# Retiming the routing inversion and the expert pipeline: spot marks split between two engines, paired weight-load semaphores, a moved store wait, and a new PE and ACT issue order

A Trainium2 kernel in raw Bass, reviewed for correctness before it was run.

## The reference

~~~python
import numpy as np
import jax
import jax.numpy as jnp
def _softmax(x, axis=-1):
    return jax.nn.softmax(x, axis=axis)
def _gelu(x):
    return jax.nn.gelu(x, approximate=True)
def _silu(x):
    return jax.nn.silu(x)
def _sigmoid(x):
    return jax.nn.sigmoid(x)
def _layernorm(x, axis=-1, eps=1e-05):
    m = jnp.mean(x, axis=axis, keepdims=True)
    v = jnp.var(x, axis=axis, keepdims=True)
    return (x - m) / jnp.sqrt(v + eps)
def _scatter_add(tgt, idx, src, axis=0):
    return tgt.at[idx].add(src)
def _segment_sum(src, seg, n):
    return jax.ops.segment_sum(src, seg, n)
kernel_name = 'mk_seq_postln_d1_jaxref_r8_ce12b5'
def setup_inputs(seed: int=0):
    np.random.seed(seed)
    _w = jnp.asarray
    def _L0_attn_setup():
        import jax, jax.numpy as jnp
        import numpy as np
        LN_EPS = 1e-05
        DENOM_EPS = 1e-06
        NUM_HEADS = 16
        def _layer_norm(x, gamma, beta):
            mu = jnp.mean(x, axis=-1, keepdims=True)
            var = jnp.mean(jnp.square(x - mu), axis=-1, keepdims=True)
            return (x - mu) * jax.lax.rsqrt(var + LN_EPS) * gamma + beta
        key = jax.random.key(seed)
        k1, k2, k3 = jax.random.split(key, 3)
        B, L, D = (4, 512, 128)
        x = jax.random.normal(k1, (B, L, D), dtype=jnp.float32)
        gamma = jnp.ones((D,), dtype=jnp.float32)
        beta = jnp.zeros((D,), dtype=jnp.float32)
        Wqkv = jax.random.normal(k2, (D, 3 * D), dtype=jnp.float32) / np.sqrt(D)
        Wout = jax.random.normal(k3, (D, D), dtype=jnp.float32) / np.sqrt(D)
        return {'x': x, 'gamma': gamma, 'beta': beta, 'Wqkv': Wqkv, 'Wout': Wout}
    _L0_attn_in = _L0_attn_setup()
    def _L0_ffn_setup():
        import jax, jax.numpy as jnp
        import numpy as np
        B, S, D, E, F = (2, 256, 128, 14, 256)
        key = jax.random.key(seed)
        k = jax.random.split(key, 4)
        h = jax.random.normal(k[0], (B, S, D), dtype=jnp.float32)
        router_w = jax.random.normal(k[1], (D, E), dtype=jnp.float32) * 0.02
        w1 = jax.random.uniform(k[2], (E, D, F), dtype=jnp.float32, minval=-1.0, maxval=1.0) * float(np.sqrt(6.0 / D))
        w2 = jax.random.uniform(k[3], (E, F, D), dtype=jnp.float32, minval=-1.0, maxval=1.0) * float(np.sqrt(6.0 / F))
        b1 = jnp.zeros((E, F), dtype=jnp.float32)
        b2 = jnp.zeros((E, D), dtype=jnp.float32)
        return {'h': h, 'router_w': router_w, 'w1': w1, 'b1': b1, 'w2': w2, 'b2': b2}
    _L0_ffn_in = _L0_ffn_setup()
    _d = {'L0_attn_x': _L0_attn_in['x'], 'L0_attn_gamma': _L0_attn_in['gamma'], 'L0_attn_beta': _L0_attn_in['beta'], 'L0_attn_Wqkv': _L0_attn_in['Wqkv'], 'L0_attn_Wout': _L0_attn_in['Wout'], 'L0_ffn_router_w': _L0_ffn_in['router_w'], 'L0_ffn_w1': _L0_ffn_in['w1'], 'L0_ffn_b1': _L0_ffn_in['b1'], 'L0_ffn_w2': _L0_ffn_in['w2'], 'L0_ffn_b2': _L0_ffn_in['b2']}
    _x0 = _d['L0_attn_x']
    _d['L0_attn_x'] = jax.random.normal(jax.random.fold_in(jax.random.key(seed), 1), (2, 1024, 128), dtype=_x0.dtype)
    del _x0
    return _d
def reference(L0_attn_x, L0_attn_gamma, L0_attn_beta, L0_attn_Wqkv, L0_attn_Wout, L0_ffn_router_w, L0_ffn_w1, L0_ffn_b1, L0_ffn_w2, L0_ffn_b2):
    def _L0_attn_ref(x, gamma, beta, Wqkv, Wout):
        import jax, jax.numpy as jnp
        import numpy as np
        LN_EPS = 1e-05
        DENOM_EPS = 1e-06
        NUM_HEADS = 16
        def _layer_norm(x, gamma, beta):
            mu = jnp.mean(x, axis=-1, keepdims=True)
            var = jnp.mean(jnp.square(x - mu), axis=-1, keepdims=True)
            return (x - mu) * jax.lax.rsqrt(var + LN_EPS) * gamma + beta
        B, L, D = x.shape
        H = NUM_HEADS
        HD = D // H
        residual = x
        xn = _layer_norm(x, gamma, beta)
        qkv = (xn @ Wqkv).reshape(B, L, 3, H, HD)
        qkv = jnp.transpose(qkv, (2, 0, 3, 1, 4))
        q, k, v = (qkv[0], qkv[1], qkv[2])
        q = jax.nn.elu(q) + 1.0
        k = jax.nn.elu(k) + 1.0
        kv = jnp.einsum('bhld,bhle->bhde', k, v)
        qkv_out = jnp.einsum('bhld,bhde->bhle', q, kv)
        denom = jnp.einsum('bhld,bhd->bhl', q, k.sum(axis=2)) + DENOM_EPS
        out = qkv_out / denom[..., None]
        out = jnp.transpose(out, (0, 2, 1, 3)).reshape(B, L, D)
        return residual + out @ Wout
    def _L0_ffn_ref(h, router_w, w1, b1, w2, b2):
        import jax, jax.numpy as jnp
        import numpy as np
        B, S, D, E, F = (2, 256, 128, 14, 256)
        Bb, Ss, Dd = h.shape
        x = h.reshape(-1, Dd)
        logits = x @ router_w
        assignments = jnp.argmax(logits, axis=-1)
        probs = jax.nn.softmax(logits, axis=-1)
        weights = jnp.take_along_axis(probs, assignments[:, None], axis=1)[:, 0]
        hid = jnp.einsum('nd,edf->nef', x, w1) + b1
        hid = jax.nn.gelu(hid, approximate=False)
        all_out = jnp.einsum('nef,efd->ned', hid, w2) + b2
        sel = jnp.take_along_axis(all_out, assignments[:, None, None], axis=1)[:, 0, :]
        moe_out = (sel * weights[:, None]).reshape(Bb, Ss, Dd)
        return moe_out
    x = L0_attn_x
    x = _layernorm(x + _L0_attn_ref(x, L0_attn_gamma, L0_attn_beta, L0_attn_Wqkv, L0_attn_Wout), axis=-1)
    x = _layernorm(x + _L0_ffn_ref(x, L0_ffn_router_w, L0_ffn_w1, L0_ffn_b1, L0_ffn_w2, L0_ffn_b2), axis=-1)
    return x
_drawn_inputs = setup_inputs
def setup_inputs(seed=0):
    import zlib
    import numpy as np
    out = dict(_drawn_inputs(seed))
    spreads = {'L0_attn_gamma': (1.0, 0.6),
     'L0_attn_beta': (0.0, 0.1),
     'L0_ffn_b1': (0.0, 0.784),
     'L0_ffn_b2': (0.0, 0.769)}
    factors = {}
    for name, (base, spread) in spreads.items():
        noise = np.random.default_rng([zlib.crc32(name.encode()), seed]).standard_normal(out[name].shape)
        drawn = base * np.exp(spread * noise) if base else spread * noise
        out[name] = jnp.asarray(drawn.astype(out[name].dtype))
    for name, factor in factors.items():
        out[name] = (out[name] * factor).astype(out[name].dtype)
    return out
~~~

## The kernel before

This version passed the check below.

Parts that the change does not touch are left out, as marked.

~~~python
from contextlib import ExitStack
import concourse.bass as bass
from concourse import mybir
F32 = mybir.dt.float32
BF16 = mybir.dt.bfloat16
F16 = mybir.dt.float16
I32 = mybir.dt.int32
ALU = mybir.AluOpType
ACT = mybir.ActivationFunctionType
AX = mybir.AxisListType.X
P = 128
D = 128
H, HD = 16, 8
E, F = 14, 256
B, S = 2, 1024
NT = B * S // P
C = 4
NC = NT // C
CB = NC // B
JB = S // P
FC = F // P
ROW = D + 1
WB = F + FC
LN_EPS = 1e-5
DENOM_EPS = 1e-6
U = 4
NP = NT + E - 1
TE = NT + 1
DL = D + E
NPAIR = 2
PT = NT // NPAIR
ROOT_D = D ** -0.5
EPS_PARTS = [(0, 9.98377799987793e-07), (32, 1.622538547962904e-09), (64, -3.3928415632544784e-13)]
GROUPS = [(0, 1), (1, 2), (2, 4), (4, 6), (6, 8), (8, 11), (11, 14), (14, 16)]
POWERS = 6
POWER_BEFORE = {0: 1, 1: 2, 3: 3, 4: 4, 6: 5}
SHIFT_AFTER = {15: 1, 17: 2, 20: 3, 22: 4, 24: 5}
APPLY_AFTER = {16: [1], 18: [2], 19: [3], 21: [4], 22: [5], 23: [6], 24: [7], 25: [8], 26: [9], 27: [10],
               28: [11, 12, 13, 14, 15]}
MAGIC = float(0x5F3759DF)
SHARE_ROW = ROW + 1
X1_ACT = [4, 6, 8, 12]
X1_POOL = [0, 2, 4, 4]
KNOWN = "count() gives the number of experts that begin at or before a step, at most E - 1"
def done_after(j):
    return j - (E - 1) if 0 <= j - (E - 1) < NT else None
def group_of(t):
    return [start <= t < end for start, end in GROUPS].index(True)
def build(nc, x, gamma, beta, wqkv, wout, router_w, w1, b1, w2, b2, out):
    with ExitStack() as ctx:
        def sb(name, shape, dt=F32):
            return ctx.enter_context(nc.sbuf_tensor(name, shape, dt))
        def ps(name, shape):
            return ctx.enter_context(nc.psum_tensor(name, shape, F32))
        def sem(name):
            return ctx.enter_context(nc.semaphore(name))
        x1_rows = nc.dram_tensor("x1_rows", [B * S, ROW], F32, kind="Internal").ap()
        out_rows = out.rearrange("b s d -> (b s) d")
        ident = sb("ident", [P, P])
# ... lines 60 to 135 left out
        top = sb("top", [P, NT])
        is_top = sb("is_top", [P, PT, E])
        ranked = sb("ranked", [P, PT, E])
        first = sb("first", [P, NT])
        chosen = sb("chosen", [P, NT, E], BF16)
        lower = sb("lower", [P, NT, E], BF16)
        below = sb("below", [P, NT, E])
        scaled = sb("scaled", [P, NT, E])
        e_exp = sb("e_exp", [P, NT, E])
        e_sum = sb("e_sum", [P, NT])
        place_m = sb("place_m", [P, NT, E])
        place_i = sb("place_i", [P, NT], I32)
        tile_i = sb("tile_i", [P, NT], I32)
        spot = sb("spot", [P, NT])
        in_tile = sb("in_tile", [P, NT, NT])
        ids = sb("ids", [P, NT, NT], F16)
        at_spot = sb("at_spot", [P, NT, P], BF16)
        source = sb("source", [P, NT], I32)
        begin_i = sb("begin_i", [P, E], I32)
        begun = sb("begun", [P, E])
        count = sb("count", [P, 1])
        step_row = sb("step_row", [1, 64], I32)
        after_b = sb("after_b", [P, NT, E + 1])
        owner = sb("owner", [P, NT, E])
        share = sb("share", [P, NT, SHARE_ROW])
        acc = sb("acc", [P, NT, ROW])
        xs_t = sb("xs_t", [P, NT, P])
        hid = sb("hid", [P, U, FC, P])
        res = k_parts[:, 0:NT, :]
        st3 = sb("st3", [P, NT, 6])
# ... lines 166 to 217 left out
        ve3_ok, rstd3_ok, shift3_ok = sem("ve3_ok"), sem("rstd3_ok"), sem("shift3_ok")
        mv_ok, std_ok, neg2m_ok, shift_ok, x_ones = sem("mv_ok"), sem("std_ok"), sem("neg2m_ok"), sem("shift_ok"), sem("x_ones")
        xn0_ok, xn_ok = sem("xn0_ok"), sem("xn_ok")
        xt_ps, xt_ok = sem("xt_ps"), sem("xt_ok")
# ... lines 222 to 226 left out
        sum_ps, sum_ok, ks_ok = sem("sum_ps"), sem("sum_ok"), sem("ks_ok")
        at_ps, at_ok, kvt_ps, kvt_ok = sem("at_ps"), sem("at_ok"), sem("kvt_ps"), sem("kvt_ok")
        m_ps, m_ok = sem("m_ps"), sem("m_ok")
        den_ps, rden_ok, wide_ok, rt_ps, qs_ok = sem("den_ps"), sem("rden_ok"), sem("wide_ok"), sem("rt_ps"), sem("qs_ok")
        wo_ps, pre_ok, lg_ok = sem("wo_ps"), sem("pre_ok"), sem("lg_ok")
        x1_ok, x1p_ok = sem("x1_ok"), sem("x1p_ok")
        under_ok = sem("under_ok")
        chosen_ok, lower_ok = sem("chosen_ok"), sem("lower_ok")
        below_ok, eexp_ok = sem("below_ok"), sem("eexp_ok")
        weight_ok = sem("weight_ok")
        rk_ps, tile_ok, in_tile_ok, ids_ok, spot_ok = (sem("rk_ps"), sem("tile_ok"), sem("in_tile_ok"), sem("ids_ok"),
                                                       sem("spot_ok"))
        src_ps, source_ok = sem("src_ps"), sem("source_ok")
        count_ok, row_ps, steps_ok = sem("count_ok"), sem("row_ps"), sem("steps_ok")
        x1_out = sem("x1_out")
        acc_in = [sem(f"acc_in{t}") for t in range(NT)]
        share_ok = sem("share_ok")
        px_ps, px_ok = sem("px_ps"), sem("px_ok")
        h_ps, hid_ok, y_ps, y_free = sem("h_ps"), sem("hid_ok"), sem("y_ps"), sem("y_free")
        y_ok, y0_ok, st3_ok, mv3_ok = sem("y_ok"), sem("y0_ok"), sem("st3_ok"), sem("mv3_ok")
        w1_cur_in = [sem(f"w1_cur_in{j}") for j in range(NP)]
        out_in = sem("out_in")
        block = ctx.enter_context(nc.Block())
        N_CONSTS = 8
        (P_IDENT0, P_IDENT, P_CEN, P_EXPONENT, P_HM0, P_HM1, P_HEAD, P_BLOCKS, P_BEF0, P_BEFORE,
         P_PRIO, P_STEP, P_SLOT, P_COL, P_TOKENS) = range(1, 16)
        def experts(engine):
            return nc.values_load_multi_w_load_instructions(step_row[0:1, 0:NP], engines=[engine.engine],
                                                            min_val=0, max_val=E - 1,
                                                            skip_runtime_bounds_check_because=KNOWN)[1]
        def tiles(engine):
            return nc.values_load_multi_w_load_instructions(step_row[0:1, 32:32 + NP], engines=[engine.engine],
                                                            min_val=0, max_val=NT - 1,
                                                            skip_runtime_bounds_check_because=KNOWN)[1]
        def tile_of(j, e):
            return nc.s_assert_within(j - e[j], max(0, j - (E - 1)), min(j, NT - 1),
                                      skip_runtime_bounds_check_because=KNOWN)
        @block.sync
        def _(sp):
# ... lines 266 to 273 left out
            sp.dma_start(wo_sb[:], wout).then_inc(wout_in, 16)
            for c in range(NC):
                sp.wait_ge(x_in[c], 16)
            sp.wait_ge(wqkv_in, 16)
            sp.wait_ge(rw_in, 16)
            sp.dma_start(w1_sb[:, :, 0:F], w1.rearrange("e d f -> d e f")).then_inc(w1_in, 16)
            sp.dma_start(w2_sb[:], w2.rearrange("e (c f) d -> f e c d", f=P)).then_inc(w2_in, 16)
            sp.wait_ge(b2_split, 1)
            sp.wait_ge(b2k_zero, 1)
            for i in range(3):
                sp.dma_start(b2_k[i:i + 1, :], b2_part[:, i, :]).then_inc(b2k_in, 16)
            def store_x1(c):
                b, h = c // CB, c % CB
                sp.wait_ge(x1_ok, X1_ACT[c])
                if X1_POOL[c]:
                    sp.wait_ge(x1p_ok, X1_POOL[c])
                sp.wait_ge(weight_ok, c // CB + 1)
                dst = x1_rows.rearrange("(b p j) d -> b p j d", b=B, j=JB)[b][:, C * h:C * h + C, :]
                sp.dma_start(dst, rows[:, C * c:C * c + C, :]).then_inc(x1_out, 16)
            def load_w1(j):
                sp.dma_start(w1_cur[:, j, :],
                             w1_sb[:, bass.ds(e[j], 1), :].rearrange("p a n -> p (a n)")).then_inc(w1_cur_in[j], 16)
            for c in range(NC):
                store_x1(c)
            sp.wait_ge(w1_in, 16)
            sp.wait_ge(b1_ok, 1)
            sp.wait_ge(steps_ok, 1)
            e = experts(sp)
            for j in range(NP):
                load_w1(j)
            sp.wait_ge(out_in, 16 * NT)
        @block.gpsimd
        def _(pool):
            pool.memset(ones[:], 1.0).then_inc(filler_ok, 1)
# ... lines 308 to 312 left out
            pool.wait_ge(pool_c, P_IDENT)
            pool.tensor_scalar(cen_r[:, 0:D], ident[:], -1.0 / D, None, ALU.add).then_inc(pool_c, 1)
            pool.memset(exponent[:], -0.5).then_inc(pool_c, 1)
            pool.memset(head_mask[:], 1.0).then_inc(pool_c, 1)
# ... lines 317 to 329 left out
            def norm1(c):
                pool.wait_ge(x_in[c], 16)
                pool.wait_ge(shift_ok, 1)
                for t in range(C * c, C * c + C):
                    pool.tensor_scalar(xn[:, t, 0:D], x_sb[:, t, :], rstd[:, t:t + 1], shift[:, t:t + 1],
                                       ALU.mult, ALU.add).then_inc(xn_ok, 1)
            def spread(c):
                o = slice(C * c, C * c + C)
                pool.wait_ge(rstd_ok, c + 1)
                pool.tensor_tensor(std[:, o], ve[:, o], rstd[:, o], ALU.mult).then_inc(std_ok, 1)
            def key_bias():
                pool.wait_ge(bk_all_ok, 1)
# ... lines 342 to 353 left out
            def means():
                pool.wait_ge(mv_ok, NC)
                pool.tensor_scalar(neg2m[:], mv[:, :, 0], -2.0, None, ALU.mult).then_inc(neg2m_ok, 1)
                pool.tensor_scalar(neg2m_s[:], mv[:, :, 0], -2.0 * ROOT_D, None, ALU.mult).then_inc(neg2m_ok, 1)
            def token_ids():
                pool.wait_ge(in_tile_ok, 1)
                pool.tensor_tensor(ids[:], in_tile[:], token_no[:].unsqueeze(2).to_broadcast([P, NT, NT]),
                                   ALU.mult).then_inc(ids_ok, 1)
            def split_b2():
                pool.wait_ge(b2_in, 16)
# ... lines 364 to 378 left out
            def rstd_2(c):
                o = slice(C * c, C * c + C)
                pool.wait_ge(var2_ok, C * c + C)
                pool.tensor_scalar(ve2[:, o], var2[:, o], LN_EPS, None, ALU.add).then_inc(ve2_ok, 1)
                pool.wait_ge(ve2_ok, c + 1)
                power(rstd2[:, o], ve2[:, o], rstd2_ok)
                pool.wait_ge(rstd2_ok, c + 1)
                pool.tensor_tensor(shift2[:, o], neg2m[:, o], rstd2[:, o], ALU.mult).then_inc(shift2_ok, 1)
            def soften(p):
                o = slice(PT * p, PT * p + PT)
                pool.wait_ge(under_ok, p + 1)
                pool.wait_ge(rstd2_ok, CB * p + CB)
                pool.tensor_tensor(scaled[:, o, :], below[:, o, :], rstd2[:, o].unsqueeze(2).to_broadcast([P, PT, E]),
                                   ALU.mult).then_inc(below_ok, 1)
            def x1(c):
                pool.wait_ge(shift2_ok, c + 1)
                for t in range(C * c, C * c + 2):
                    pool.tensor_scalar(rows[:, t, 0:D], pre[:, t, :], rstd2[:, t:t + 1], shift2[:, t:t + 1],
                                       ALU.mult, ALU.add).then_inc(x1p_ok, 1)
            pool.memset(xn[:, :, D:D + 1], 1.0).then_inc(x_ones, 1)
            pool.memset(bk_k[:], 0.0).then_inc(bk_s, 1)
            pool.memset(before[:], 1.0).then_inc(pool_c, 1)
# ... lines 401 to 422 left out
            split_b2()
            first_biases()
            rstd_2(0)
            rstd_2(1)
            soften(0)
            x1(1)
            rstd_2(2)
            rstd_2(3)
            soften(1)
            x1(2)
            token_ids()
            last_token = pool.to_reg(B * S - 1)
            pool.wait_ge(x1_out, 16 * NC)
            pool.wait_ge(source_ok, 1)
            for t in range(NT):
                if t >= 4:
                    pool.wait_ge(px_ok, t - 3)
                pool.indirect_dma_start(acc[:, t, :], None, x1_rows,
                                        bass.IndirectOffsetOnAxis(ap=source[:, t:t + 1], axis=0),
                                        bounds_check=last_token, oob_is_err=False).then_inc(acc_in[t], 16)
            def power_of(g):
                start, end = GROUPS[g]
                pool.wait_ge(ve3_ok, g + 1)
                power(rstd3[:, start:end], ve3[:, start:end], rstd3_ok)
            def apply_first():
                pool.wait_ge(rstd3_ok, 1)
                pool.tensor_scalar(res[:, 0, :], acc[:, 0, 0:D], mv3[:, 0, 0:1], rstd3[:, 0:1],
                                   ALU.subtract, ALU.mult).then_inc(y0_ok, 1)
            def store(t):
                if t == 0:
                    pool.wait_ge(y0_ok, 1)
                else:
                    pool.wait_ge(y_ok, t)
                pool.indirect_dma_start(out_rows, bass.IndirectOffsetOnAxis(ap=source[:, t:t + 1], axis=0),
                                        res[:, t, :], None, bounds_check=last_token,
                                        oob_is_err=False).then_inc(out_in, 16)
# ... lines 459 to 465 left out
        def _(act):
# ... lines 467 to 500 left out
            def q(c):
                o = slice(c * C * P, (c + 1) * C * P)
                act.wait_ge(q_ps, c + 1)
                if c == 0:
                    act.wait_ge(bias_ok, 2)
                act.activation(q_exp[:, o], ps_q[:], ACT.Exp, bias=bq[:]).then_inc(q_act, 1)
                act.activation(q_pos[:, o], ps_q[:], ACT.Relu, bias=bq[:]).then_inc(q_act, 1)
            def k(c):
                o = slice(C * c, C * c + C)
                act.wait_ge(k_ps, c + 1)
                act.activation(k_exp[:, o, :], k_of(c)[:, :, 0:D], ACT.Exp).then_inc(k_act, 1)
                act.activation(k_pos[:, o, :], k_of(c)[:, :, 0:D], ACT.Relu).then_inc(k_act, 1)
            def sums(b):
                act.wait_ge(sum_ps, b + 1)
# ... lines 515 to 528 left out
            def squares(c, tiles=range(C)):
                act.wait_ge(pre_ok, c + 1)
                act.wait_ge(neg2m_ok, 2)
                for t in tiles:
                    t += C * c
                    act.activation(rows[:, t, 0:D], pre[:, t, :], ACT.Square, bias=neg2m_s[:, t:t + 1], scale=ROOT_D,
                                   accum_out=var2[:, t:t + 1]).then_inc(var2_ok, 1)
            def eexp(p):
                o = slice(PT * p, PT * p + PT)
                act.wait_ge(below_ok, p + 1)
                act.activation(e_exp[:, o, :], scaled[:, o, :], ACT.Exp).then_inc(eexp_ok, 1)
            def x1(c, tiles=range(C)):
                act.wait_ge(shift2_ok, c + 1)
                for t in tiles:
                    t += C * c
                    act.activation(rows[:, t, 0:D], pre[:, t, :], ACT.Identity, bias=shift2[:, t:t + 1],
                                   scale=rstd2[:, t:t + 1]).then_inc(x1_ok, 1)
            act.preload_act_table(ACT.Exp)
            vectors()
            scale_weight(0, wk_r[:, 0:D], wqkv_sb[:, D:2 * D])
            key_bias()
            router_centred()
            scale_weight(1, wqv_g[:, 0, :], wqkv_sb[:, 0:D])
            xt(0)
            router_weights()
            biases()
            xt(1)
            q(0)
            k(0)
            k(1)
# ... lines 559 to 577 left out
            heads_out(1)
            widen(3)
            squares(1, range(2, C))
            x1(0)
            squares(2)
            eexp(0)
            squares(3)
            x1(1, range(2, C))
            x1(2, range(2, C))
            x1(3, range(0, 2))
            eexp(1)
            x1(3, range(2, C))
            def tile_t(t):
                act.wait_ge(px_ps, t + 1)
                act.copy(xs_t[:, t, :], ps_xt[t % 2]).then_inc(px_ok, 1)
            def gelu(j, k):
                act.wait_ge(h_ps, j + 1)
                for c in range(FC):
                    act.activation(hid[:, k, c, :], ps_h[j % 2][:, c, :], ACT.Gelu,
                                   bias=w1_cur[:, j, F + c:F + c + 1]).then_inc(hid_ok, 1)
            def apply(t):
                act.wait_ge(shift3_ok, group_of(t))
                act.activation(res[:, t, :], acc[:, t, 0:D], ACT.Identity, bias=shift3[:, t:t + 1],
                               scale=rstd3[:, t:t + 1]).then_inc(y_ok, 1)
            act.preload_act_table(ACT.Gelu)
            tile_t(0)
            gelu(0, 0)
            tile_t(1)
            tile_t(2)
            for j in range(NP):
                if j + 1 < NP:
                    gelu(j + 1, (j + 1) % U)
                if j + 3 < NT:
                    tile_t(j + 3)
                for t in APPLY_AFTER.get(j, ()):
                    apply(t)
        @block.vector
        def _(dve):
            links = [0]
            def link(ins):
                links[0] += 1
                ins.then_inc(dve_s, 1)
                dve.wait_ge(dve_s, links[0])
            def step(ins):
                links[0] += 1
                ins.then_inc(dve_s, 1)
                return links[0]
            def after(n):
                dve.wait_ge(dve_s, n)
            def constants():
                dve.wait_ge(pool_c, P_TOKENS)
                dve.tensor_copy(prio[:], prio_i[:]).then_inc(consts_ok, 1)
                dve.tensor_copy(slot_no[:], slot_i[:]).then_inc(consts_ok, 1)
                dve.tensor_copy(col_no[:], col_i[:]).then_inc(consts_ok, 1)
                dve.tensor_copy(token_no[:], token_i[:]).then_inc(consts_ok, 1)
                dve.tensor_scalar(far[:], step_i[:], float(NT - 1), float(4 * NT), ALU.is_ge,
                                  ALU.mult).then_inc(consts_ok, 1)
                dve.memset(after_b[:, :, E:E + 1], 0.0).then_inc(consts_ok, 1)
                dve.wait_ge(consts_ok, N_CONSTS - 2)
                dve.tensor_tensor(step_e[:], far[:], step_i[:], ALU.add).then_inc(consts_ok, 1)
                dve.wait_ge(consts_ok, N_CONSTS - 1)
                dve.tensor_scalar(reach[:], step_e[:], float(P), float(P - 1), ALU.mult, ALU.add).then_inc(consts_ok, 1)
                dve.wait_ge(consts_ok, N_CONSTS)
            def apply1(c):
                dve.wait_ge(rstd_ok, c + 1)
                for t in range(C * c, C * c + C):
                    dve.tensor_scalar(xn[:, t, 0:D], x_sb[:, t, :], mv[:, t, 0:1], rstd[:, t:t + 1],
                                      ALU.subtract, ALU.mult).then_inc(xn0_ok, 1)
            def shift1(c):
                o = slice(C * c, C * c + C)
                dve.wait_ge(rstd_ok, c + 1)
                dve.scalar_tensor_tensor(out=shift[:, o], in0=mv[:, o, 0], scalar=-1.0, in1=rstd[:, o],
                                         op0=ALU.mult, op1=ALU.mult).then_inc(shift_ok, 1)
            def eps_parts():
                dve.memset(eps_k[:], 0.0).then_inc(eps_zero, 1)
# ... lines 653 to 659 left out
            def stats1(c):
# ... lines 661 to 669 left out
                dve.tensor_scalar(ve[:, C * c:C * c + C], mv[:, C * c:C * c + C, 1], LN_EPS, None,
                                  ALU.add).then_inc(ve_ok, 1)
            def elu_q(c):
                o = slice(c * C * P, (c + 1) * C * P)
                dve.wait_ge(q_act, 2 * c + 2)
                dve.scalar_tensor_tensor(out=q_t[:, C * c:C * c + C, :].rearrange("p i n -> p (i n)"), in0=q_exp[:, o],
                                         scalar=1.0, in1=q_pos[:, o], op0=ALU.min, op1=ALU.add).then_inc(q_ok, 1)
            def elu_k(c):
                o = slice(C * c, C * c + C)
                dve.wait_ge(k_act, 2 * c + 2)
                dve.scalar_tensor_tensor(out=k_sb[:, o, :], in0=k_exp[:, o, :], scalar=1.0, in1=k_pos[:, o, :],
                                         op0=ALU.min, op1=ALU.add).then_inc(k_ok, 1)
            def logits_x(c):
                o = slice(C * c, C * c + C)
                dve.wait_ge(k_act, 2 * c + 2)
                dve.wait_ge(std_ok, c + 1)
                dve.scalar_tensor_tensor(out=from_x[:, o, :], in0=k_of(c)[:, :, D:DL], scalar=2.0,
                                         in1=std[:, o].unsqueeze(2).to_broadcast([P, C, E]),
                                         op0=ALU.mult, op1=ALU.mult).then_inc(from_x_ok, 1)
            def key_sums(b):
                dve.wait_ge(sum_ok, b + 1)
                dve.wait_ge(pool_c, P_BLOCKS)
                dve.tensor_scalar(ks_w[:, b, :], blocks[:].rearrange("p h e -> p (h e)"), a_sb[:, b, D:D + 1], None,
                                  ALU.mult).then_inc(ks_ok, 1)
            def own_heads(b):
                dve.wait_ge(kvt_ps, b + 1)
                dve.tensor_tensor(kv_t[:, b, :], ps_kvt, blocks[:].rearrange("p h e -> p (h e)"),
                                  ALU.mult).then_inc(kvt_ok, 1)
            def denominators(c):
                dve.wait_ge(den_ps, c + 1)
                dve.reciprocal(rden[:, C * c:C * c + C, :].rearrange("p i h -> p (i h)"),
                               r_of(c).rearrange("p (a e) -> p a e", e=HD)[:, :, 0]).then_inc(rden_ok, 1)
            def divide(c):
                o = slice(C * c, C * c + C)
                dve.wait_ge(rt_ps, c + 1)
                dve.tensor_tensor(qs_t[:, o, :].rearrange("p i n -> p (i n)"), q_t[:, o, :].rearrange("p i n -> p (i n)"),
                                  r_of(c), ALU.mult).then_inc(qs_ok, 1)
            def attended(c):
                o = slice(C * c, C * c + C)
                dve.wait_ge(wo_ps, c + 1)
                dve.tensor_tensor(lg[:, o, :], o_of(c)[:, :, D:DL], from_x[:, o, :], ALU.add).then_inc(lg_ok, 1)
                dve.scalar_tensor_tensor(out=pre[:, o, :], in0=x_sb[:, o, :], scalar=2.0, in1=o_of(c)[:, :, 0:D],
                                         op0=ALU.mult, op1=ALU.add).then_inc(pre_ok, 1)
            def route_top(p):
                o = slice(PT * p, PT * p + PT)
# ... lines 715 to 718 left out
                link(dve.tensor_tensor(is_top[:], lg[:, o, :], top_b, ALU.is_equal))
                link(dve.tensor_tensor(ranked[:], is_top[:], prio_b, ALU.mult))
                link(dve.tensor_reduce(first[:, o], ranked[:], AX, ALU.max))
            def route_marks(p):
                o = slice(PT * p, PT * p + PT)
                prio_b = prio[:].unsqueeze(1).to_broadcast([P, PT, E])
                top_b = top[:, o].unsqueeze(2).to_broadcast([P, PT, E])
                first_b = first[:, o].unsqueeze(2).to_broadcast([P, PT, E])
                dve.tensor_tensor(lower[:, o, :], first_b, prio_b, ALU.is_gt).then_inc(lower_ok, 1)
                dve.tensor_tensor(chosen[:, o, :], prio_b, first_b, ALU.is_equal).then_inc(chosen_ok, 1)
                dve.tensor_tensor(below[:, o, :], lg[:, o, :], top_b, ALU.subtract).then_inc(under_ok, 1)
            def weigh(p):
                o = slice(PT * p, PT * p + PT)
                dve.wait_ge(eexp_ok, p + 1)
                link(dve.tensor_reduce(e_sum[:, o], e_exp[:, o, :], AX, ALU.add))
                dve.reciprocal(rows[:, o, D], e_sum[:, o]).then_inc(weight_ok, 1)
            def place():
                link(dve.tensor_tensor(place_m[:], ps_rank[:, 0:NT, :], chosen[:], ALU.mult))
                with nc.allow_low_precision(reason="places are whole numbers below 2**24"):
                    link(dve.tensor_reduce(place_i[:], place_m[:], AX, ALU.add))
                dve.tensor_scalar(tile_i[:], place_i[:], 7, None, ALU.logical_shift_right).then_inc(tile_ok, 1)
                dve.wait_ge(tile_ok, 1)
                link(dve.scalar_tensor_tensor(out=spot[:], in0=tile_i[:], scalar=float(-P), in1=place_i[:],
                                              op0=ALU.mult, op1=ALU.add))
                dve.tensor_tensor(in_tile[:], col_i[:, 0:NT].unsqueeze(1).to_broadcast([P, NT, NT]),
                                  tile_i[:].unsqueeze(2).to_broadcast([P, NT, NT]), ALU.is_equal).then_inc(in_tile_ok, 1)
                for t in range(NT):
                    dve.tensor_scalar(at_spot[:, t, :], col_no[:], spot[:, t:t + 1], None,
                                      ALU.is_equal).then_inc(spot_ok, 1)
                    if t == 1:
                        weigh(1)
                    if t == 3:
                        step_experts()
            def steps():
                dve.wait_ge(rk_ps, NPAIR)
                link(dve.tensor_tensor(begun[:, 1:E], ps_rank[:, NT, 1:E], reach[:, 1:E], ALU.is_le))
                dve.tensor_reduce(count[:], begun[:, 1:E], AX, ALU.add).then_inc(count_ok, 1)
            def step_experts():
                dve.wait_ge(row_ps, 1)
                dve.tensor_copy(step_row[:, 0:32], ps_row).then_inc(steps_ok, 1)
                dve.tensor_tensor(step_row[:, 32:64], col_no[0:1, 0:32], ps_row, ALU.subtract).then_inc(steps_ok, 1)
            def begins():
                link(dve.tensor_copy(begin_i[:], ps_rank[:, NT, :]))
            def sources():
                dve.wait_ge(src_ps, 1)
                dve.tensor_copy(source[:], ps_src).then_inc(source_ok, 1)
            def owned():
                link(dve.tensor_tensor(after_b[:, :, 0:E], begin_i[:].unsqueeze(1).to_broadcast([P, NT, E]),
                                       slot_no[:].unsqueeze(2).to_broadcast([P, NT, E]), ALU.is_le))
                link(dve.tensor_tensor(owner[:], after_b[:, :, 0:E], after_b[:, :, 1:E + 1], ALU.subtract))
            eps_parts()
            stats1(0)
            stats1(1)
            apply1(0)
            apply1(1)
            stats1(2)
            stats1(3)
# ... lines 776 to 818 left out
            def weighted(t):
                dve.wait_ge(acc_in[t], 16)
                dve.tensor_scalar(share[:, t, 0:E], owner[:, t, :], acc[:, t, D:D + 1], None,
                                  ALU.mult).then_inc(share_ok, 1)
            def add(j):
                tile = acc[:, bass.ds(t_of[j], 1), 0:D].rearrange("p a d -> p (a d)")
                dve.wait_ge(share_ok, min(j, NT - 1) + 1)
# ... lines 826 to 828 left out
                dve.scalar_tensor_tensor(out=tile, in0=ps_y[j % 2],
                                         scalar=share[:].rearrange("p t e -> p (t e)")[:, bass.ds(t_of[j] * ROW + j, 1)],
                                         in1=tile, op0=ALU.mult, op1=ALU.add).then_inc(y_free, 1)
            def root(g):
                o = slice(*GROUPS[g])
# ... lines 834 to 842 left out
            def shift_3(g):
# ... lines 844 to 848 left out
                dve.scalar_tensor_tensor(out=shift3[:, start:end], in0=mv3[:, start:end, 0], scalar=-1.0,
                                         in1=rstd3[:, start:end], op0=ALU.mult, op1=ALU.mult).then_inc(shift3_ok, 1)
            for j in range(NP):
                if j < NT:
# ... lines 853 to 860 left out
                for g, (start, end) in enumerate(GROUPS):
                    if t == end - 1:
                        dve.wait_ge(mv3_ok, end)
                        dve.tensor_scalar(ve3[:, start:end], mv3[:, start:end, 1], LN_EPS, None,
                                          ALU.add).then_inc(ve3_ok, 1)
                        if g >= POWERS:
                            shift_3(g)
# ... lines 868 to 870 left out
        def _(pe):
# ... lines 872 to 929 left out
            def sum_k(c):
                if c == 0:
                    pe.wait_ge(x_ones, 1)
                    pe.wait_ge(wor_ok, 1)
                elif c == CB:
# ... lines 935 to 954 left out
            def den_eps(c):
# ... lines 956 to 958 left out
                elif c == 1:
                    pe.wait_ge(xt_ok, NC)
                else:
                    pe.wait_ge(qs_ok, c - 1)
# ... lines 963 to 974 left out
            def attend(c):
                pe.wait_ge(qs_ok, c + 1)
                pe.wait_ge(m_ok, c // CB + 1)
                if c < 2:
                    pe.wait_ge(k_act, 2 * NC)
                    pe.wait_ge(from_x_ok, NC)
                else:
                    pe.wait_ge(pre_ok, c - 1)
                    pe.wait_ge(lg_ok, c - 1)
                for i in range(C):
                    last = mm(o_of(c)[:, i, 0:DL], qs_t[:, C * c + i, :], m_sb[:, c // CB, :])
                last.then_inc(wo_ps, 1)
            def ranks(p):
                pe.wait_ge(lower_ok, p + 1)
                pe.wait_ge(chosen_ok, p + 1)
                if p == 0:
                    pe.wait_ge(pool_c, P_BEFORE)
                    pe.wait_ge(q_act, 2 * NC)
                for t in range(PT * p, PT * p + PT):
                    mm(ps_rank, ones[:], lower[:, t:t + 1, :].to_broadcast([P, TE, E]), t == 0, False)
                    if t + 1 < NT:
                        mm(ps_rank[:, t + 1:NT, :], ones[:], chosen[:, t:t + 1, :].to_broadcast([P, NT - 1 - t, E]),
                           False, False)
                mm(ps_rank[:, PT * p:PT * p + PT, :], before[:], chosen[:, PT * p:PT * p + PT, :],
                   False, p == NPAIR - 1).then_inc(rk_ps, 1)
            def invert():
                pe.wait_ge(ids_ok, 1)
                pe.wait_ge(m_ok, B)
                for t in range(NT):
                    pe.wait_ge(spot_ok, t + 1)
                    last = mm(ps_src, at_spot[:, t, :], ids[:, t, :], t == 0, t == NT - 1)
                last.then_inc(src_ps, 1)
            def keep_busy(bank, n):
                for i in range(n):
                    mm(bank, ones[:], nothing[:])
            idle_k = ps_k[:, 2, 0:240]
            idle_r = ps_r[:, 0:240]
            pe.wait_ge(filler_ok, 2)
            keep_busy(idle_k, 34)
            pe.wait_ge(pool_c, P_IDENT)
            pe.wait_ge(vec_in, 48)
            pe.transpose(ps_vec, vec_rows[:], ident[0:E * FC + 2, 0:E * FC + 2]).then_inc(vec_ps, 1)
# ... lines 1017 to 1060 left out
            ranks(0)
            keep_busy(idle_r, 6)
            ranks(1)
            keep_busy(idle_r, 6)
            pe.wait_ge(count_ok, 1)
            mm(ps_row, count[:], ident[:, 0:32]).then_inc(row_ps, 1)
            keep_busy(idle_r, 6)
            invert()
            def turn(t):
                pe.wait_ge(acc_in[t], 16)
                if t >= 2:
                    pe.wait_ge(px_ok, t - 1)
                pe.transpose(ps_xt[t % 2], acc[:, t, 0:D], ident[:]).then_inc(px_ps, 1)
            def hidden(j):
                pe.wait_ge(px_ok, min(j, NT - 1) + 1)
                pe.wait_ge(w1_cur_in[j], 16)
                tile = xs_t[:, bass.ds(tile_of(j, e), 1), :].rearrange("p a n -> p (a n)")
                for c in range(FC):
                    last = mm(ps_h[j % 2][:, c, :], w1_cur[:, j, c * P:(c + 1) * P], tile)
                last.then_inc(h_ps, 1)
            def output(j):
                pe.wait_ge(hid_ok, 2 * j + 2)
                if j >= 2:
                    pe.wait_ge(y_free, j - 1)
                for c in range(FC):
                    mm(ps_y[j % 2], hid[:, j % U, c, :], w2_sb[:, bass.ds(e[j], 1), c, :].rearrange("p a n -> p (a n)"),
                       c == 0, False)
                mm(ps_y[j % 2], ones[:], b2_k[:, bass.ds(e[j] * D, D)], False, True).then_inc(y_ps, 1)
            pe.wait_ge(steps_ok, 1)
            e = experts(pe)
            pe.wait_ge(w2_in, 16)
            pe.wait_ge(b2k_in, 48)
            keep_busy(idle_r, 18)
            turn(0)
            hidden(0)
            turn(1)
            turn(2)
            for j in range(NP):
                if j + 1 < NP:
                    hidden(j + 1)
                if j + 3 < NT:
                    turn(j + 3)
                output(j)
INPUTS = ["L0_attn_x", "L0_attn_gamma", "L0_attn_beta", "L0_attn_Wqkv", "L0_attn_Wout", "L0_ffn_router_w",
          "L0_ffn_w1", "L0_ffn_b1", "L0_ffn_w2", "L0_ffn_b2"]
def kernel(**inputs):
    import numpy as np
    import concourse.bacc as bacc
    from concourse.bass_utils import run_bass_kernel_spmd
    nc = bacc.Bacc("TRN2", target_bir_lowering=False, num_devices=1)
    arrays, args = {}, []
    for name in INPUTS:
        arrays[name] = np.ascontiguousarray(inputs[name])
        args.append(nc.dram_tensor(name, arrays[name].shape, F32, kind="ExternalInput").ap())
    out = nc.dram_tensor("out", arrays["L0_attn_x"].shape, F32, kind="ExternalOutput").ap()
    build(nc, *args, out)
    result = run_bass_kernel_spmd(nc, [arrays], core_ids=[0])
    return result.results[0]["out"]
~~~

## The change

The change shortens the stretch between routing and the expert matmuls. The last two one-hot spot tiles move from VectorE to ScalarE, built as `Relu(1 - (spot - col)^2)`. The rank matmuls start on `lower` before `chosen` is ready, and the wait for the stored rows moves from the Pool queue to `sources()` on VectorE. In the expert loop, later weight loads share one semaphore per pair, and `hidden`, `turn` and `output` are reissued around step 11 so that a late gather does not stall the TensorEngine.

~~~diff
--- before.py
+++ after.py
@@ -38,13 +38,18 @@
 APPLY_AFTER = {16: [1], 18: [2], 19: [3], 21: [4], 22: [5], 23: [6], 24: [7], 25: [8], 26: [9], 27: [10],
                28: [11, 12, 13, 14, 15]}
 MAGIC = float(0x5F3759DF)
 SHARE_ROW = ROW + 1
+SPOTS_DVE = 14
+ALONE = 5
 X1_ACT = [4, 6, 8, 12]
 X1_POOL = [0, 2, 4, 4]
+LATE = 11
 KNOWN = "count() gives the number of experts that begin at or before a step, at most E - 1"
 def done_after(j):
     return j - (E - 1) if 0 <= j - (E - 1) < NT else None
+def load_of(j):
+    return j if j < ALONE else ALONE + (j - ALONE) // 2
 def group_of(t):
     return [start <= t < end for start, end in GROUPS].index(True)
 def build(nc, x, gamma, beta, wqkv, wout, router_w, w1, b1, w2, b2, out):
     with ExitStack() as ctx:
@@ -149,8 +154,9 @@
         spot = sb("spot", [P, NT])
         in_tile = sb("in_tile", [P, NT, NT])
         ids = sb("ids", [P, NT, NT], F16)
         at_spot = sb("at_spot", [P, NT, P], BF16)
+        off_spot = sb("off_spot", [P, 2, P])
         source = sb("source", [P, NT], I32)
         begin_i = sb("begin_i", [P, E], I32)
         begun = sb("begun", [P, E])
         count = sb("count", [P, 1])
@@ -235,17 +241,18 @@
         below_ok, eexp_ok = sem("below_ok"), sem("eexp_ok")
         weight_ok = sem("weight_ok")
         rk_ps, tile_ok, in_tile_ok, ids_ok, spot_ok = (sem("rk_ps"), sem("tile_ok"), sem("in_tile_ok"), sem("ids_ok"),
                                                        sem("spot_ok"))
+        spots_ok, off_ok, late_ok = sem("spots_ok"), sem("off_ok"), sem("late_ok")
         src_ps, source_ok = sem("src_ps"), sem("source_ok")
         count_ok, row_ps, steps_ok = sem("count_ok"), sem("row_ps"), sem("steps_ok")
         x1_out = sem("x1_out")
         acc_in = [sem(f"acc_in{t}") for t in range(NT)]
         share_ok = sem("share_ok")
         px_ps, px_ok = sem("px_ps"), sem("px_ok")
         h_ps, hid_ok, y_ps, y_free = sem("h_ps"), sem("hid_ok"), sem("y_ps"), sem("y_free")
         y_ok, y0_ok, st3_ok, mv3_ok = sem("y_ok"), sem("y0_ok"), sem("st3_ok"), sem("mv3_ok")
-        w1_cur_in = [sem(f"w1_cur_in{j}") for j in range(NP)]
+        w1_cur_in = [sem(f"w1_cur_in{k}") for k in range(load_of(NP - 1) + 1)]
         out_in = sem("out_in")
         block = ctx.enter_context(nc.Block())
         N_CONSTS = 8
         (P_IDENT0, P_IDENT, P_CEN, P_EXPONENT, P_HM0, P_HM1, P_HEAD, P_BLOCKS, P_BEF0, P_BEFORE,
@@ -291,9 +298,9 @@
                 dst = x1_rows.rearrange("(b p j) d -> b p j d", b=B, j=JB)[b][:, C * h:C * h + C, :]
                 sp.dma_start(dst, rows[:, C * c:C * c + C, :]).then_inc(x1_out, 16)
             def load_w1(j):
                 sp.dma_start(w1_cur[:, j, :],
-                             w1_sb[:, bass.ds(e[j], 1), :].rearrange("p a n -> p (a n)")).then_inc(w1_cur_in[j], 16)
+                             w1_sb[:, bass.ds(e[j], 1), :].rearrange("p a n -> p (a n)")).then_inc(w1_cur_in[load_of(j)], 16)
             for c in range(NC):
                 store_x1(c)
             sp.wait_ge(w1_in, 16)
             sp.wait_ge(b1_ok, 1)
@@ -431,9 +438,8 @@
             soften(1)
             x1(2)
             token_ids()
             last_token = pool.to_reg(B * S - 1)
-            pool.wait_ge(x1_out, 16 * NC)
             pool.wait_ge(source_ok, 1)
             for t in range(NT):
                 if t >= 4:
                     pool.wait_ge(px_ok, t - 3)
@@ -542,8 +548,18 @@
                 for t in tiles:
                     t += C * c
                     act.activation(rows[:, t, 0:D], pre[:, t, :], ACT.Identity, bias=shift2[:, t:t + 1],
                                    scale=rstd2[:, t:t + 1]).then_inc(x1_ok, 1)
+            def late_spots():
+                act.wait_ge(spots_ok, 1)
+                for t in range(SPOTS_DVE, NT):
+                    act.activation(off_spot[:, t - SPOTS_DVE, :], col_no[:], ACT.Square, bias=spot[:, t:t + 1],
+                                   scale=-1.0).then_inc(off_ok, 1)
+                act.wait_ge(x_ones, 1)
+                for t in range(SPOTS_DVE, NT):
+                    act.wait_ge(off_ok, t - SPOTS_DVE + 1)
+                    act.activation(at_spot[:, t, :], off_spot[:, t - SPOTS_DVE, :], ACT.Relu, bias=xn[:, 0, D:D + 1],
+                                   scale=-1.0).then_inc(late_ok, 1)
             act.preload_act_table(ACT.Exp)
             vectors()
             scale_weight(0, wk_r[:, 0:D], wqkv_sb[:, D:2 * D])
             key_bias()
@@ -586,8 +602,9 @@
             x1(2, range(2, C))
             x1(3, range(0, 2))
             eexp(1)
             x1(3, range(2, C))
+            late_spots()
             def tile_t(t):
                 act.wait_ge(px_ps, t + 1)
                 act.copy(xs_t[:, t, :], ps_xt[t % 2]).then_inc(px_ok, 1)
             def gelu(j, k):
@@ -606,10 +623,12 @@
             tile_t(2)
             for j in range(NP):
                 if j + 1 < NP:
                     gelu(j + 1, (j + 1) % U)
-                if j + 3 < NT:
+                if j < LATE + 1:
                     tile_t(j + 3)
+                elif j == LATE + 2:
+                    tile_t(LATE + 4)
                 for t in APPLY_AFTER.get(j, ()):
                     apply(t)
         @block.vector
         def _(dve):
@@ -737,16 +756,17 @@
                 with nc.allow_low_precision(reason="places are whole numbers below 2**24"):
                     link(dve.tensor_reduce(place_i[:], place_m[:], AX, ALU.add))
                 dve.tensor_scalar(tile_i[:], place_i[:], 7, None, ALU.logical_shift_right).then_inc(tile_ok, 1)
                 dve.wait_ge(tile_ok, 1)
-                link(dve.scalar_tensor_tensor(out=spot[:], in0=tile_i[:], scalar=float(-P), in1=place_i[:],
-                                              op0=ALU.mult, op1=ALU.add))
+                dve.scalar_tensor_tensor(out=spot[:], in0=tile_i[:], scalar=float(-P), in1=place_i[:],
+                                         op0=ALU.mult, op1=ALU.add).then_inc(spots_ok, 1)
+                dve.wait_ge(spots_ok, 1)
                 dve.tensor_tensor(in_tile[:], col_i[:, 0:NT].unsqueeze(1).to_broadcast([P, NT, NT]),
                                   tile_i[:].unsqueeze(2).to_broadcast([P, NT, NT]), ALU.is_equal).then_inc(in_tile_ok, 1)
-                for t in range(NT):
+                for t in range(SPOTS_DVE):
                     dve.tensor_scalar(at_spot[:, t, :], col_no[:], spot[:, t:t + 1], None,
                                       ALU.is_equal).then_inc(spot_ok, 1)
-                    if t == 1:
+                    if t == 0:
                         weigh(1)
                     if t == 3:
                         step_experts()
             def steps():
@@ -759,8 +779,9 @@
                 dve.tensor_tensor(step_row[:, 32:64], col_no[0:1, 0:32], ps_row, ALU.subtract).then_inc(steps_ok, 1)
             def begins():
                 link(dve.tensor_copy(begin_i[:], ps_rank[:, NT, :]))
             def sources():
+                dve.wait_ge(x1_out, 16 * NC)
                 dve.wait_ge(src_ps, 1)
                 dve.tensor_copy(source[:], ps_src).then_inc(source_ok, 1)
             def owned():
                 link(dve.tensor_tensor(after_b[:, :, 0:E], begin_i[:].unsqueeze(1).to_broadcast([P, NT, E]),
@@ -985,14 +1006,15 @@
                     last = mm(o_of(c)[:, i, 0:DL], qs_t[:, C * c + i, :], m_sb[:, c // CB, :])
                 last.then_inc(wo_ps, 1)
             def ranks(p):
                 pe.wait_ge(lower_ok, p + 1)
-                pe.wait_ge(chosen_ok, p + 1)
                 if p == 0:
                     pe.wait_ge(pool_c, P_BEFORE)
                     pe.wait_ge(q_act, 2 * NC)
                 for t in range(PT * p, PT * p + PT):
                     mm(ps_rank, ones[:], lower[:, t:t + 1, :].to_broadcast([P, TE, E]), t == 0, False)
+                pe.wait_ge(chosen_ok, p + 1)
+                for t in range(PT * p, PT * p + PT):
                     if t + 1 < NT:
                         mm(ps_rank[:, t + 1:NT, :], ones[:], chosen[:, t:t + 1, :].to_broadcast([P, NT - 1 - t, E]),
                            False, False)
                 mm(ps_rank[:, PT * p:PT * p + PT, :], before[:], chosen[:, PT * p:PT * p + PT, :],
@@ -1000,9 +1022,12 @@
             def invert():
                 pe.wait_ge(ids_ok, 1)
                 pe.wait_ge(m_ok, B)
                 for t in range(NT):
-                    pe.wait_ge(spot_ok, t + 1)
+                    if t < SPOTS_DVE:
+                        pe.wait_ge(spot_ok, t + 1)
+                    else:
+                        pe.wait_ge(late_ok, t - SPOTS_DVE + 1)
                     last = mm(ps_src, at_spot[:, t, :], ids[:, t, :], t == 0, t == NT - 1)
                 last.then_inc(src_ps, 1)
             def keep_busy(bank, n):
                 for i in range(n):
@@ -1072,9 +1097,11 @@
                     pe.wait_ge(px_ok, t - 1)
                 pe.transpose(ps_xt[t % 2], acc[:, t, 0:D], ident[:]).then_inc(px_ps, 1)
             def hidden(j):
                 pe.wait_ge(px_ok, min(j, NT - 1) + 1)
-                pe.wait_ge(w1_cur_in[j], 16)
+                pe.wait_ge(w1_cur_in[load_of(j)], 16 if j < ALONE else 32)
+                if j >= 2:
+                    pe.wait_ge(hid_ok, 2 * j - 2)
                 tile = xs_t[:, bass.ds(tile_of(j, e), 1), :].rearrange("p a n -> p (a n)")
                 for c in range(FC):
                     last = mm(ps_h[j % 2][:, c, :], w1_cur[:, j, c * P:(c + 1) * P], tile)
                 last.then_inc(h_ps, 1)
@@ -1089,18 +1116,30 @@
             pe.wait_ge(steps_ok, 1)
             e = experts(pe)
             pe.wait_ge(w2_in, 16)
             pe.wait_ge(b2k_in, 48)
-            keep_busy(idle_r, 18)
+            keep_busy(idle_r, 13)
             turn(0)
             hidden(0)
             turn(1)
             turn(2)
-            for j in range(NP):
+            for j in range(LATE):
+                hidden(j + 1)
+                turn(j + 3)
+                output(j)
+            hidden(LATE + 1)
+            turn(LATE + 3)
+            hidden(LATE + 2)
+            output(LATE)
+            output(LATE + 1)
+            hidden(LATE + 3)
+            turn(LATE + 4)
+            output(LATE + 2)
+            hidden(LATE + 4)
+            output(LATE + 3)
+            for j in range(LATE + 4, NP):
                 if j + 1 < NP:
                     hidden(j + 1)
-                if j + 3 < NT:
-                    turn(j + 3)
                 output(j)
 INPUTS = ["L0_attn_x", "L0_attn_gamma", "L0_attn_beta", "L0_attn_Wqkv", "L0_attn_Wout", "L0_ffn_router_w",
           "L0_ffn_w1", "L0_ffn_b1", "L0_ffn_w2", "L0_ffn_b2"]
 def kernel(**inputs):
~~~

## The check

The check is the build for the chip, then a run in the instruction-level simulator with its race detector on. The run must end, and the outputs must be finite and agree with the reference within bounds. The ways it can end:

A. it passes
B. a data race: two accesses to the same memory (SBUF, PSUM or DRAM) that nothing orders, a PSUM bank conflict among them
C. a semaphore race: a wait that different increments can meet, or an increment or clear that is not ordered with a wait and can change what the wait sees
D. deadlock or hang: instructions wait on each other for ever, whether the build finds the cycle, the simulator stops, or the run times out
E. NaN or inf turns up in an output or on the way
F. wrong values: finite, but they differ from the reference by more than the check allows
G. a read of memory that was never written or still holds another tile's data, or an access out of bounds
H. the build refuses the kernel: no space, an operand or instruction that the hardware rules do not allow, or a check of the builder such as low-precision accumulation
I. the chip stops the program with an error

## The review, before the run

**PE and ACT order around LATE = 11.** PE issues hidden 1–11, turn 3–13 and output 0–10. It then issues hidden(12), turn(14), hidden(13), output(11), output(12), hidden(14), turn(15), output(13), hidden(15), output(14). The last loop issues hidden 16–28 and output 15–28, so every index appears once.

ACT issues tile_t 0–2, then 3–14 for `j < LATE + 1`, and tile 15 at j = 13 after gelu(14).

Tight waits:
- hidden(13) needs px_ok 14 (tile 13, ACT trip 10) and hid_ok 24 (gelu(11), same trip).
- hidden(14) needs px_ok 15. tile_t(14) follows gelu(12) and needs only turn(14), already issued.
- hidden(15) needs px_ok 16. tile_t(15) follows gelu(14), whose hidden(14) and turn(15) precede hidden(15) on PE.
- output(12) needs hid_ok 26 and y_free 11; output(13) needs hid_ok 28 and y_free 12.

No cycle appears.

**PSUM reuse.** hidden(13) now precedes output(11), so the old implicit protection of `ps_h` is gone. The new `pe.wait_ge(hid_ok, 2 * j - 2)` is exactly gelu(j-2) finished, the previous reader of `ps_h[j % 2]`. `turn` still waits `px_ok, t - 1`, and `output` still waits `y_free, j - 1`. The engine pairs that overlap (hidden against gelu, turn against tile_t, output against add) already overlapped before, so no new bank pairing arises.

**SBUF reuse.** gelu(13) overwrites `hid` slot 1, last read by output(9), which precedes hidden(13). gelu(15) overwrites slot 3, and output(11) precedes hidden(15). add(j) may rewrite any tile of `acc` up to min(j, 15). turn(14) precedes output(11) and turn(15) precedes output(13), so each tile is transposed before it is updated.

**Paired weight loads.** `load_of` gives 0–4 alone, then 24 loads in 12 full pairs, indices 5–16. The array has `load_of(28) + 1 = 17` semaphores. Each paired wait is 32, the complete sum, so a partial mix of two DMAs cannot satisfy it. SP issues all loads without intermediate waits. The semaphore total falls by 12 and rises by 3.

**x1_out moved.** `sources()` waits 64 and its copy increments `source_ok`; Pool waits `source_ok` before gathering, so the DRAM order is kept transitively. SP's last store needs weight_ok 2 from `weigh(1)`, now at t = 0 of `place()` and ahead of `sources()`. It also needs x1_ok 12, issued before `late_spots()`, and Pool's `x1(2)`. None of these waits on `source_ok`.

**late_spots.** `spots_ok` is incremented by the instruction that writes `spot`. `col_no` was finished earlier, since DVE waited on `consts_ok`. `off_spot` is written then read on ACT behind `off_ok` 1 and 2. `at_spot` tiles 14 and 15 reach PE through `late_ok` 1 and 2; tiles 0–13 use `spot_ok` 1–14. Spots and columns are whole numbers 0–127, so the square is 0 or at least 1 and at most 16129. Relu then gives exactly 1 or 0 in bf16. Square and Relu run before the Gelu table preload.

The bias `xn[:, 0, D:D+1]` is the ones column. It is ordered by `x_ones`, and the shown norm writes stop at column D. Its dtype is in lines not shown; routing precision suggests fp32.

**ranks.** The first `lower` matmul (t == 0) still starts the whole 17 × 14 region and everything later accumulates. DVE touches no PSUM between `lower` and `chosen`, so the earlier start loses no protection of the bank. The sum is unchanged.

**Space.** `off_spot` adds 1 KiB per partition. The large buffers are many and not all declarations are shown, so this cannot be closed completely.

**Least trust:** the hand-written PE order from `hidden(LATE + 1)` to `output(LATE + 3)` against ACT's tile order. The trace above closes it. The remaining doubt is SBUF room and unseen waits on `spot_ok`.

Chances: A 0.88, B 0.03, C 0.01, D 0.03, E 0.005, F 0.015, G 0.01, H 0.015, I 0.005.

Forecast: A.

## The result

The version passed the check. It also gave the right result on a Trainium2 chip.

## Which parts matter

Each of these was run through the same check:

- the change without its part at lines 435 to 590 (from `pool.wait_ge(x1_out, 16 * NC)`) of the kernel before: deadlocked ("DeadlockException: Deadlock detected! / simulate(): machine quiescent with 24 timeline(s) still parked — deadlock: /   core 0 I-1051: parked on SemWait { wait: SyncWait { sync_type: semaphore, id: 196, ant_name: Some("src_ps"), wait_mode: sem_ge_imm, wait_value: Some(1), wait_reg: None }, receive_overhead_ns: 7 }")
- the change without its part at lines 989 to 1004 (from `pe.wait_ge(chosen_ok, p + 1)`) of the kernel before: deadlocked ("DeadlockException: Deadlock detected! / simulate(): machine quiescent with 24 timeline(s) still parked — deadlock: /   core 0 I-1058: parked on SemWait { wait: SyncWait { sync_type: semaphore, id: 196, ant_name: Some("src_ps"), wait_mode: sem_ge_imm, wait_value: Some(1), wait_reg: None }, receive_overhead_ns: 7 }")

## Why

**The spot split is the part the runs decide.** The change moves tiles 14 and 15 in three places. `place()` on VectorE loops over `range(SPOTS_DVE)`, which gives 14 increments of `spot_ok`. `late_spots()` on ScalarE gives two increments of `late_ok`. `invert()` on the TensorEngine waits `spot_ok` 1 to 14 for t = 0 to 13, then `late_ok` 1 and 2.

In both runs with a part left out, one of these three kept its old form:

- Lines 435 to 590 left out: `late_spots()` and its call are gone, so `late_ok` stays 0. Tile 14 of `invert()` waits for `late_ok` 1.
- Lines 989 to 1004 left out: `invert()` waits `spot_ok` 15 at t = 14, while VectorE increments it 14 times.

The code order gives the holder. `last.then_inc(src_ps, 1)` stands after the TensorEngine's whole loop, so it is never reached. In the code shown, the only wait on `src_ps` is in `sources()` on VectorE, and the tool printed a timeline parked on `src_ps` with wait_value 1. VectorE waits for the TensorEngine, which waits for an increment nobody makes. The restored order in `ranks()` and the restored Pool wait do not explain these hangs.

**The moved store wait.** `sources()` waits `x1_out` for 16 * NC, then copies and increments `source_ok`. Pool waits `source_ok` before its gathers of `x1_rows`, so the DRAM order still holds. VectorE does not block itself: `weigh(1)`, which the last stores need, is traced in `place()` at t = 0. Since `sources()` waits `x1_out` before `src_ps`, the parked wait also shows that `x1_out` reached 64 in both hung runs. Dropping the Pool wait without adding this one would leave nothing shown between stores and gathers (not run).

**The issue order around step 11.** Before, `hidden(j)` for j of 2 or more followed `output(j - 2)`, whose wait is `hid_ok` 2j - 2. Now `hidden(13)` precedes `output(11)`. The new line `pe.wait_ge(hid_ok, 2 * j - 2)` gives the same value, 24, so gelu(11) has finished with that half of `ps_h`. Without it, the link would be `px_ok` 14, from `tile_t(13)` later in ScalarE's trip 10; whether that suffices was not run.

The cycle check closes as well. `hidden(14)` waits `px_ok` 15, from `tile_t(14)` in ScalarE's trip 11, ahead of gelu(14) in trip 13. Had `tile_t(14)` come after gelu(14), gelu(14) would wait for `hidden(14)` and `hidden(14)` for `tile_t(14)` (not run).

**Paired weight loads.** NP is 29 and ALONE is 5, so 24 loads fill twelve pairs and each pair's semaphore ends at 32, the value waited for. A wait of 16 on a pair would be unsound: the Trainium skill, DMA: Bandwidth & Descriptors, states that increments of two transfers in flight can fill one another's count. An odd remainder would leave the last wait of 32 at 16 for ever. Neither was run.

**Numerics.** Spots and columns are whole numbers from 0 to 127, so the ideal square is 0 or at least 1. `Relu` of one minus it marks the matching column alone. The bias is the ones column, behind `x_ones`.

**Not settled.** No run isolates the `hid_ok` wait, the pairing, the moved `x1_out` wait or the early `lower` matmuls. The pass covers them only together.

## On a chip

The Trainium skill, ScalarE: Activation LUTs, says that activations come from tables with a per-function error budget, 1 ULP for square. A simulator pass alone is no proof that the two ScalarE tiles stay clean marks on silicon. The run on a Trainium2 chip gave the right result, so the marks were clean enough in the run made; nothing shown covers other inputs.

## The review in hindsight

The review forecast A, and the version passed. The step that the runs bear out is the count in "`at_spot` tiles 14 and 15 reach PE through `late_ok` 1 and 2; tiles 0–13 use `spot_ok` 1–14". The two runs with a part left out broke that match and hung. Its trace of the hand-written order also held: it noticed that `hidden(13)` had overtaken `output(11)` and that `hid_ok` 2j - 2 restores the lost protection. It closed the moved store wait by finding `weigh(1)` ahead of `sources()`.

One remark concerns emphasis, not an error. The review gave least trust to the TensorEngine and ScalarE order around step 11 and gave the match of the spot handoff's counts one sentence. That handoff spans three engine programs that must change together, and both runs with a part left out hang there. The review did mention unseen waits on `spot_ok` as a remaining doubt, which points at the same spot.

## What to carry to other kernels

When work moves from one engine to another, count the producer's increments on both engines against every wait of the consumer: a side left in the old form can hang, as both runs with a part left out did. A printed parked wait may be one step downstream, so follow its semaphore back to the instruction that should raise it and look at the waits in front of that instruction. When DMAs in flight together share a semaphore, wait for the full sum that includes all of them.
